# Two-layer decoder: attention, cross-attention, mixture of experts, Mamba and FFN

A Trainium2 kernel in Tile, and a series of changes to it. Each change is traced through the code, then its result is given.

The kernel keeps the 2048 token rows as sixteen `x` tiles in SBUF and adds each sublayer's result into them. In `l0_cross` a loop over batches runs eight score steps per batch; `outputs` trails `scores` by two steps, and the table `between` places the projections, the normalisation by row sums and the shared MoE work of other batches between them. TensorE instructions issued through `pin` keep program order, while ScalarE, VectorE and GPSIMD work may be reordered when it is ready. Every tag owns a fixed number of slots in its pool, and the first write of a new tile waits until the readers of an earlier tile have released a slot. Dependencies between engines are tracked per tile and turned into semaphores automatically.

## The inputs

The reference program's inputs, by name, type and shape:

~~~text
x: float32 [8, 256, 512]
ctx_2048: float32 [8, 256, 512]
mask_BxS2_ik0: int32 [8, 256]
L0_attn_w_qkv: float32 [1536, 512]
L0_attn_w_out: float32 [512, 512]
L0_attn_w_c1: float32 [128, 512]
L0_attn_w_c2: float32 [1, 128]
L0_xattn_Wq: float32 [512, 512]
L0_xattn_bq: float32 [512]
L0_xattn_Wk: float32 [512, 512]
L0_xattn_bk: float32 [512]
L0_xattn_Wv: float32 [512, 512]
L0_xattn_bv: float32 [512]
L0_xattn_Wo: float32 [512, 512]
L0_xattn_bo: float32 [512]
L0_xattn_ln_gamma: float32 [512]
L0_xattn_ln_beta: float32 [512]
L0_xattn_residual_scale: float32 []
L0_ffn_gate_weight: float32 [64, 512]
L0_ffn_Wg: float32 [64, 352, 512]
L0_ffn_Wu: float32 [64, 352, 512]
L0_ffn_Wd: float32 [64, 512, 352]
L0_ffn_Sg: float32 [704, 512]
L0_ffn_Su: float32 [704, 512]
L0_ffn_Sd: float32 [512, 704]
L1_attn_in_proj_w: float32 [1284, 512]
L1_attn_conv_w: float32 [768, 4]
L1_attn_conv_b: float32 [768]
L1_attn_dt_bias: float32 [4]
L1_attn_A_log: float32 [4]
L1_attn_D: float32 [4]
L1_attn_norm_w: float32 [512]
L1_attn_out_proj_w: float32 [512, 512]
L1_xattn_gamma: float32 []
L1_ffn_Wr: float32 [512, 8]
L1_ffn_br: float32 [8]
L1_ffn_W1: float32 [512, 2048]
L1_ffn_b1: float32 [2048]
L1_ffn_W2: float32 [2048, 512]
L1_ffn_b2: float32 [512]
L1_ffn_A1: float32 [8, 16, 512]
L1_ffn_B1: float32 [8, 2048, 16]
L1_ffn_A2: float32 [8, 16, 2048]
L1_ffn_B2: float32 [8, 512, 16]
~~~

## The kernel

This version passes the check below. Parts that the changes do not touch are left out, as marked.

~~~python
from contextlib import ExitStack
import numpy as np
import concourse.bass as bass
from concourse import mybir
F32 = mybir.dt.float32
I32 = mybir.dt.int32
U32 = mybir.dt.uint32
U8 = mybir.dt.uint8
BF16 = mybir.dt.bfloat16
AF = mybir.ActivationFunctionType
ALU = mybir.AluOpType
AX = mybir.AxisListType
PSUM = bass.MemoryType.PSUM
DRAM = bass.MemoryType.DRAM
P = 128
B, S, D = 8, 256, 512
T = B * S
NT = T // P
HC = D // P
LN_EPS = 1e-5
HD = 32
SCALE = HD**-0.5
NEG = -1e30
E0, M0, CAP, TOPK, NG, TG = 64, 352, 192, 6, 8, 3
MS, MB = 704, 118
EXPERT_BLOCKS = ((0, 128), (128, 112), (240, 112))
NSLOT = E0 * CAP
NSC = NSLOT // P
BAD = 16384
NH1, NST = 4, 128
E1, F1, R1 = 8, 2048, 16
LORA = 2.0
CONST_W = {
# ... lines 34 to 37 left out
NORM_W = {"sel": 56, "spread": HC * P}
COL_W = {"bq": 4, "bk": 4, "conv_b": 6, "conv_w": 24, "norm_w": 4, "b1": 16, "end": 1}
ROW_W = {
# ... lines 41 to 43 left out
SMALL_W = {"gate": HC * E0, "wr": HC * E1, "wdt": HC * NH1}
FFN_W = {"a1": HC * P, "b2l": D}
def offsets(widths):
    at, out = 0, {}
    for name, w in widths.items():
        out[name] = (at, at + w)
        at += w
    return out
class Decoder:
    def __init__(self, ctx, tc, a, out):
        self.tc, self.nc, self.a, self.out = tc, tc.nc, a, out
        self.cpool = ctx.enter_context(tc.tile_pool(name="const", bufs=1))
        self.xpool = ctx.enter_context(tc.tile_pool(name="x", bufs=1))
        self.wpool = ctx.enter_context(tc.tile_pool(name="w", bufs=8))
        self.dram = ctx.enter_context(tc.tile_pool(name="dram", bufs=1, space=DRAM))
    def pool(self, name, bufs=2):
        return self.tc.tile_pool(name=name, bufs=bufs, reuse_waits="tile")
    def psum(self, name):
        return self.tc.tile_pool(name=name, bufs=1, space=PSUM, reuse_waits="tile")
    def bank(self, tag):
        return self.ps.tile([P, 512], F32, tag=tag, name=tag, bufs=4 if tag == "sc" else 2)
    def weight(self, src, n, w, rows=P):
        t = self.wpool.tile([P, 2048], F32, tag="w", name="w")
        v = t[:rows, : n * w].rearrange("p (n w) -> p n w", n=n)
        self.nc.sync.dma_start(v, src)
        return v
    def pin(self, ins):
        return self.tc.keep_in_program_order(ins)
    def mm(self, out, lhs, rhs, start=True, stop=True):
        self.pin(self.nc.tensor.matmul(out, lhs, rhs, start=start, stop=stop))
    def load_constants(self):
        nc, a = self.nc, self.a
        c = self.cpool.tile([P, sum(CONST_W.values())], F32, name="c_const")
# ... lines 77 to 80 left out
        for i in range(NT):
            t = self.xpool.tile([P, D], F32, name=f"x{i}")
            nc.sync.dma_start(t, a["x"][i * P : (i + 1) * P, :])
            self.x.append(t)
        c = self.cpool.tile([P, sum(COL_W.values())], F32, name="c_cols")
        nc.sync.dma_start(c, a["cols"])
        self.col = {k: c[:, lo:hi] for k, (lo, hi) in offsets(COL_W).items()}
        c = self.cpool.tile([P, sum(ROW_W.values())], F32, name="c_rows")
        nc.sync.dma_start(c, a["rows"].partition_broadcast(P))
        self.row = {k: c[:, lo:hi] for k, (lo, hi) in offsets(ROW_W).items()}
        c = self.cpool.tile([P, sum(SMALL_W.values())], F32, name="c_small")
        nc.sync.dma_start(c, a["small"])
        self.small = {k: c[:, lo:hi] for k, (lo, hi) in offsets(SMALL_W).items()}
        self.nhalf = self.cpool.tile([P, 16], F32, name="c_nhalf")
        nc.vector.memset(self.nhalf, -0.5)
    def stage_constants(self, pool, name, widths):
        c = pool.tile([P, sum(widths.values())], F32, name=name)
        self.nc.sync.dma_start(c, self.a[name])
        return {k: c[:, lo:hi] for k, (lo, hi) in offsets(widths).items()}
    def rsqrt(self, pool, v, eps, tag):
        nc = self.nc
        n = v.shape[1]
        e = pool.tile([P, n], F32, tag=tag + "e", name=tag + "e")
        nc.vector.tensor_scalar(e, v, eps, None, ALU.add)
        r = pool.tile([P, n], F32, tag=tag + "r", name=tag + "r")
        nc.gpsimd.tensor_tensor(r, e, self.nhalf[:, :n], ALU.pow)
        return r
    def layernorm(self, pool, src, dst=None):
        nc = self.nc
        st = pool.tile([P, 6], F32, tag="ln_st", name="ln_st")
        nc.vector.bn_stats(st, src)
        mv = pool.tile([P, 2], F32, tag="ln_mv", name="ln_mv")
        nc.vector.bn_aggr(mv, st)
        r = self.rsqrt(pool, mv[:, 1:2], LN_EPS, "ln")
        if dst is None:
            dst = pool.tile([P, D], F32, tag="xn", name="xn", bufs=3)
        nc.vector.tensor_scalar(dst, src, mv[:, 0:1], r, ALU.subtract, ALU.mult)
        return dst
    def transpose(self, src, dst, n=HC):
        nc = self.nc
        t = self.bank("pt")
        for c in range(n):
            nc.tensor.transpose(t[:, c * P : (c + 1) * P], src[:, c * P : (c + 1) * P], self.ident)
        nc.any.tensor_copy(dst, t[:, : n * P].rearrange("p (c t) -> p c t", c=n))
    def project(self, out, lhs, rhs, n=HC):
        for c in range(n):
            self.nc.tensor.matmul(out, lhs(c), rhs(c), start=c == 0, stop=c == n - 1)
    def nan_clean(self, pool, src, tag, late=False, bufs=2):
        nc = self.nc
        shape = list(src.shape)
        fin = pool.tile(shape, U8, tag="fin", name="fin")
        nc.vector.tensor_scalar(fin, src, 0.0, 0.0, ALU.mult, ALU.is_equal)
        pos = pool.tile(shape, F32, tag="pos", name="pos", bufs=1)
        nc.gpsimd.tensor_scalar(pos, src, 0.0, 1e4, ALU.max, ALU.min)
        got = pool.tile(shape, F32, tag=tag, name=tag, bufs=bufs)
        nc.vector.tensor_scalar(got, src, 0.0, -1e4, ALU.min, ALU.max)
        (nc.gpsimd if late else nc.vector).tensor_tensor(got, got, pos, ALU.add)
        nc.vector.copy_predicated(got, fin, src)
        return got
    def diag(self, pool, r, n, tag="dg"):
        d = pool.tile([P, n, P], F32, tag=tag, name=tag, bufs=3)
        self.nc.gpsimd.tensor_tensor(
            d,
            self.ident.unsqueeze(1).to_broadcast([P, n, P]),
            r.unsqueeze(2).to_broadcast([P, n, P]),
            ALU.mult,
        )
        return d
    def l0_attention(self):
        nc, a = self.nc, self.a
        LEAD = 10
        W = 3 * P // 2
# ... lines 153 to 160 left out
        with ExitStack() as ctx:
# ... lines 162 to 164 left out
            bank = lambda: ps.tile([P, D], F32, tag="mm", name="mm", bufs=2)
            identb = one.tile([P, P], BF16, name="identb")
            nc.vector.tensor_copy(identb, self.ident)
            minus = one.tile([P, HC, P], BF16, name="minus")
# ... lines 169 to 174 left out
            def product(terms):
                for n, (out, lhs, rhs) in enumerate(terms):
                    self.mm(out, lhs, rhs, start=n == 0, stop=n == len(terms) - 1)
            def open_mm(out, lhs, rhs, start, stop):
                self.pin(nc.tensor.matmul(out, lhs, rhs, start=start, stop=stop, skip_group_check=True))
            def normal(b):
                made[b]["xn"] = [self.layernorm(pool, self.x[2 * b + i]) for i in range(2)]
            def turn(b):
                xnT = pool.tile([P, HC, S], F32, tag="xnT", name="xnT")
                for i, xn in enumerate(made[b]["xn"]):
                    t = bank()
                    for c in range(HC):
                        blk = slice(c * P, (c + 1) * P)
                        self.pin(nc.tensor.transpose(t[:, blk], xn[:, blk], self.ident))
                    nc.scalar.copy(xnT[:, :, i * P : (i + 1) * P], t.rearrange("p (c t) -> p c t", c=HC))
                made[b]["xnT"] = xnT
            def features(b, name, o):
                w = wq if name == "q" else wk
                t = bank()
                for h in range(2):
                    n = 2 * o + h
                    product([
                        (t[:, half(h)], w[:, c, n * P : (n + 1) * P], made[b]["xnT"][:, c, :])
                        for c in range(HC)
                    ])
                two = lambda v: v.rearrange("p (h t) -> p h t", h=2)
                twice = lambda v: v.unsqueeze(1).to_broadcast([P, 2, S])
                got = pool.tile([P, D], F32, tag=f"{name}{o}", name=f"{name}{o}", bufs=3)
                nc.scalar.copy(got, t)
                turned = pool.tile([P, D], F32, tag="turned", name="turned")
                nc.vector.stream_shuffle(turned, got, pairs)
                nc.gpsimd.tensor_tensor(two(got), two(got), twice(cos), ALU.mult)
                nc.gpsimd.tensor_tensor(two(turned), two(turned), twice(sin), ALU.mult)
                nc.vector.tensor_tensor(got, got, turned, ALU.add)
                made[b][f"{name}{o}"] = got
            def values(b, i):
                t = bank()
                product([(t, made[b]["xnT"][:, c, i * P : (i + 1) * P], wv[:, c, :]) for c in range(HC)])
                v = made[b][f"v{i}"] = pool.tile([P, D], F32, tag=f"v{i}", name=f"v{i}", bufs=3)
                nc.scalar.copy(v, t)
            def step(n):
# ... lines 216 to 218 left out
                if b1 < B:
                    g, h = divmod(s1, 2)
                    q, k, o = made[b1][f"q{g // 2}"], made[b1][f"k{g // 2}"], g % 2 * S
                    sc = ps.tile([P, 2, D], F32, tag="s", name="s")
# ... lines 223 to 225 left out
                if 0 <= n and b2 < B:
# ... lines 227 to 229 left out
                    st = ps.tile([P, 2, D], F32, tag="st", name="st")
# ... lines 231 to 236 left out
                if b1 < B:
                    if s1 == 0:
                        made[b1]["m"] = pool.tile([P, 2, 4, HC], F32, tag="m", name="m", bufs=6)
                    g, h = divmod(s1, 2)
                    for j in (2 * h, 2 * h + 1):
                        for i, (lo, hi) in enumerate(((0, P), (P, P + W))):
                            seen = pool.tile([P, W], F32, tag="seen", name="seen")
# ... lines 244 to 249 left out
                if 0 <= n and b2 < B:
# ... lines 251 to 256 left out
                    if h == 1:
                        made[b2][g] = pool.tile([P, 4, W + P], F32, tag="e", name="e", bufs=3)
# ... lines 259 to 261 left out
            def split(b):
                parts = pool.tile([P, 2, P], BF16, tag="parts", name="parts")
# ... lines 264 to 266 left out
                for n in range(3):
                    at = cols[:, :, :, n : n + 3 * HC : 3]
                    nc.vector.tensor_copy(at, m)
                    if n < 2:
                        rest = pool.tile([P, 2, 4, HC], F32, tag="m", name="m", bufs=6)
# ... lines 272 to 274 left out
            def turn_maxima(b):
                t = ps.tile([P, 2 * D], BF16, tag="mm", name="mt", bufs=2)
                for i in range(2):
                    self.pin(nc.tensor.transpose(t[:, i * P : (i + 1) * P], made[b]["parts"][:, i, :], identb))
                mT = made[b]["mT"] = pool.tile([P, S], BF16, tag="mT", name="mT")
                nc.scalar.copy(mT, t[:, :S])
            def outputs(b, g, which):
                w = made[b]
                e = w[g]
                if which == "acc":
                    if g % 2 == 0:
                        w["acc"] = ps.tile([P, D], F32, tag="acc", name="acc")
                    first, o, lhs = g % 2 == 0, g % 2 * S, lambda i, j: w[f"v{i}"][:, (4 * g + j) * HD : (4 * g + j + 1) * HD]
                else:
                    if g == 0:
                        w["sums"] = ps.tile([P, S], F32, tag="sums", name="sums")
# ... lines 291 to 297 left out
                if which == "acc" and g % 2 == 1:
                    w[f"o{g // 2}"] = o = pool.tile([P, D], F32, tag=f"o{g // 2}", name=f"o{g // 2}")
                    nc.scalar.copy(o, w["acc"])
                if which == "sums" and g == 3:
                    w["r"] = r = pool.tile([P, S], F32, tag="r", name="r")
                    nc.vector.reciprocal(r, w["sums"])
            def divide(b, o):
                w = made[b]
                t = bank()
                for h in range(2):
                    g = 2 * o + h
                    self.mm(t[:, half(h)], spread[:, g * P : (g + 1) * P], w["r"])
                nc.vector.tensor_tensor(w[f"o{o}"], w[f"o{o}"], t, ALU.mult)
            def result(b, i):
                w = made[b]
                t = bank()
                product([
                    (t, w[f"o{c // 2}"][:, c % 2 * S + i * P : c % 2 * S + (i + 1) * P], wo[:, c, :])
                    for c in range(HC)
                ])
                x = self.x[2 * b + i]
                nc.vector.tensor_tensor(x, x, t, ALU.add)
# ... lines 320 to 339 left out
    def l0_cross(self, front):
# ... lines 341 to 344 left out
        LO, HI = float(np.exp(np.float32(-50.0))), float(np.exp(np.float32(50.0)))
        head = lambda j: slice(j * HD, (j + 1) * HD)
        half = lambda h: slice(h * S, (h + 1) * S)
        with ExitStack() as ctx:
            one = ctx.enter_context(self.pool("b0c", 1))
            pool = ctx.enter_context(self.pool("b0"))
            ps = ctx.enter_context(self.psum("b0p"))
            bank = lambda: ps.tile([P, D], F32, tag="mm", name="mm", bufs=2)
            res = one.tile([P, 1], F32, name="res")
            nc.vector.tensor_scalar(res, self.row["res"], 0.0, 0.3, ALU.max, ALU.min)
            mi = one.tile([P, 2 * B], I32, name="mi")
            nc.sync.dma_start(mi, a["maskT"])
            upper = one.tile([P, 2 * B], F32, name="upper")
            nc.vector.tensor_copy(upper, mi)
            nc.vector.tensor_scalar(upper, upper, 0.5, HI, ALU.is_gt, ALU.mult)
            nc.vector.tensor_scalar(upper, upper, LO, None, ALU.max)
            at = self.stage_constants(one, "norm", NORM_W)
            sel, spread = at["sel"], at["spread"]
            made = {b: {} for b in range(B)}
            moe = front(one, pool, bank)
            def product(terms):
                for n, (out, lhs, rhs) in enumerate(terms):
                    self.mm(out, lhs, rhs, start=n == 0, stop=n == len(terms) - 1)
            def context(b):
                made[b]["ct"] = []
                for c in range(HC // 2):
                    t = pool.tile([P, 2 * S], F32, tag="raw", name="raw")
                    nc.sync.dma_start(
                        t.rearrange("p (c t) -> p c t", c=2),
                        a["ctxT"][2 * c * P : 2 * (c + 1) * P, half(b)].rearrange("(c p) t -> p c t", p=P),
                    )
                    made[b]["ct"].append(self.nan_clean(pool, t, f"ct{c}", True, 1))
            def normal(b):
                made[b]["xn"] = [pool.tile([P, D], F32, tag="xn", name="xn", bufs=3) for _ in range(2)]
                for i, xn in enumerate(made[b]["xn"]):
                    self.layernorm(pool, self.x[2 * b + i], xn)
            def turn(b):
                xnT = pool.tile([P, HC, S], F32, tag="xnT", name="xnT", bufs=1)
                for i, xn in enumerate(made[b]["xn"]):
                    t = bank()
                    for c in range(HC):
                        blk = slice(c * P, (c + 1) * P)
                        self.pin(nc.tensor.transpose(t[:, blk], xn[:, blk], self.ident))
                    nc.scalar.copy(xnT[:, :, i * P : (i + 1) * P], t.rearrange("p (c t) -> p c t", c=HC))
                made[b]["xnT"] = xnT
            def features(b, name, o):
                w, bias = (wq, "bq") if name == "q" else (wk, "bk")
                t = bank()
                raw = pool.tile([P, 2 * S], F32, tag="raw", name="raw")
                for h in range(2):
                    n = 2 * o + h
                    if name == "q":
                        src = [made[b]["xnT"][:, c, :] for c in range(HC)]
                    else:
                        src = [made[b]["ct"][c // 2][:, half(c % 2)] for c in range(HC)]
                    product([(t[:, half(h)], w[:, c, n * P : (n + 1) * P], src[c]) for c in range(HC)])
                for h in range(2):
                    n = 2 * o + h
                    nc.scalar.activation(
                        raw[:, half(h)], t[:, half(h)], AF.Identity, bias=self.col[bias][:, n : n + 1]
                    )
                made[b][f"{name}{o}"] = self.nan_clean(pool, raw, f"{name}{o}", True)
            def values(b, i):
                t = bank()
                ct = made[b]["ct"]
                product([
                    (t, ct[c // 2][:, c % 2 * S + i * P : c % 2 * S + (i + 1) * P], wv[:, c, :])
                    for c in range(HC)
                ])
                raw = pool.tile([P, D], F32, tag="raw", name="raw")
                nc.vector.tensor_tensor(raw, t, self.row["bv"], ALU.add)
                made[b][f"v{i}"] = self.nan_clean(pool, raw, f"v{i}", True)
            def scores(b, s):
                g, kc = divmod(s, 2)
                w, o = made[b], g % 2 * S
                q, k = w[f"q{g // 2}"], w[f"k{g // 2}"]
                if kc == 0:
                    w["st"] = ps.tile([P, 4, 2, S], F32, tag="st", name="st")
                st = w["st"]
                for j in range(4):
                    self.mm(st[:, j, kc, :], k[head(j), o + kc * P : o + (kc + 1) * P], q[head(j), o : o + S])
                e = pool.tile([P, 4, S], F32, tag="e", name="e", bufs=3)
                nc.scalar.activation(e, st[:, :, kc, :], AF.Exp, scale=SCALE)
                low = pool.tile([P, 4, S], F32, tag="low", name="low", bufs=1)
                nc.vector.tensor_scalar(low, e, 1.0, LO, ALU.min, ALU.max)
                nc.vector.scalar_tensor_tensor(e, e, 1.0, low, ALU.max, ALU.mult)
                nc.vector.tensor_scalar(e, e, upper[:, 2 * b + kc : 2 * b + kc + 1], None, ALU.min)
                w[s] = e
            def outputs(b, s):
                g, kc = divmod(s, 2)
                w = made[b]
                e = w.pop(s)
                if s % 4 == 0:
                    w["acc"] = ps.tile([P, D], F32, tag="acc", name="acc")
                if s == 0:
                    w["sums"] = ps.tile([P, S], F32, tag="sums", name="sums")
                for j in range(4):
                    h = slice((4 * g + j) * HD, (4 * g + j + 1) * HD)
                    self.mm(w["acc"][head(j), half(g % 2)], w[f"v{kc}"][:, h], e[:, j, :], kc == 0, kc == 1)
                for j in range(4):
                    self.mm(w["sums"][head(j), :], sel[:, 24 - 8 * g : 56 - 8 * g], e[:, j, :], s == 0, s == 7)
                if s % 4 == 3:
                    w[f"o{g // 2}"] = o = pool.tile([P, D], F32, tag=f"o{g // 2}", name=f"o{g // 2}", bufs=2 - g // 2)
                    nc.scalar.copy(o, w["acc"])
                if s == 7:
                    w["r"] = r = pool.tile([P, S], F32, tag="r", name="r", bufs=1)
                    nc.scalar.copy(r, w["sums"])
                    nc.vector.scalar_tensor_tensor(r, r, 1e-8, r, ALU.mult, ALU.add)
                    nc.vector.reciprocal(r, r)
            def divide(b, o):
                w = made[b]
                t = bank()
                for h in range(2):
                    g = 2 * o + h
                    self.mm(t[:, half(h)], spread[:, g * P : (g + 1) * P], w["r"])
                nc.vector.tensor_tensor(w[f"o{o}"], w[f"o{o}"], t, ALU.mult)
            def result(b, i):
                w = made[b]
                t = bank()
                product([
                    (t, w[f"o{c // 2}"][:, c % 2 * S + i * P : c % 2 * S + (i + 1) * P], wo[:, c, :])
                    for c in range(HC)
                ])
                raw = pool.tile([P, D], F32, tag="raw", name="raw")
                nc.vector.tensor_tensor(raw, t, self.row["bo"], ALU.add)
                d = self.nan_clean(pool, raw, "d")
                mu = pool.tile([P, 1], F32, tag="mu", name="mu")
                nc.scalar.activation(d, d, AF.Copy, scale=res, accum_out=mu)
                nc.vector.tensor_scalar(mu, mu, -1.0 / D, None, ALU.mult)
                nc.scalar.activation(d, d, AF.Identity, bias=mu)
                var = pool.tile([P, 1], F32, tag="var", name="var")
                nc.scalar.activation(raw, d, AF.Square, accum_out=var)
                nc.vector.tensor_scalar(var, var, 1.0 / D, None, ALU.mult)
                r = self.rsqrt(pool, var, LN_EPS, "ln")
                nc.scalar.activation(d, d, AF.Copy, scale=r)
                nc.gpsimd.tensor_tensor(d, d, self.row["ln_g"], ALU.mult)
                nc.gpsimd.tensor_tensor(d, d, self.row["ln_b"], ALU.add)
                x = self.x[2 * b + i]
                nc.gpsimd.tensor_tensor(x, x, d, ALU.add)
            context(0)
            normal(0)
            features(0, "k", 0)
            features(0, "k", 1)
            turn(0)
            for o in range(2):
                features(0, "q", o)
            for i in range(2):
                values(0, i)
            context(1)
            hidden = lambda m: [(-2 - m // 4, lambda b, m=m + i: moe["hidden"](b, m)) for i in range(2)]
            between = (
                [(1, lambda b: features(b, "k", 0)), *hidden(4)],
                [(1, lambda b: features(b, "k", 1)), (1, lambda b: values(b, 0))],
                [(-3, lambda b: moe["down"](b, 0)), (1, lambda b: values(b, 1)), (-2, moe["normal"])],
                [(-3, lambda b: moe["down"](b, 1)), (1, turn)],
                [(-1, lambda b: divide(b, 0)), (1, lambda b: features(b, "q", 0)), (-2, moe["turn"])],
                [(-1, lambda b: divide(b, 1)), (-2, moe["route"]), (1, lambda b: features(b, "q", 1)), (2, context)],
                [(-1, lambda b: result(b, 0)), *hidden(0), (-2, moe["slots"])],
                [(-1, lambda b: result(b, 1)), *hidden(2)],
            )
            for b in range(B + 3):
                for s in range(8):
                    if b < B:
                        scores(b, s)
                        if s == 1 and b + 1 < B:
                            normal(b + 1)
                    p = 8 * b + s - 2
                    if 0 <= p < 8 * B:
# ... lines 513 to 518 left out
    def l0_moe(self, outer):
        nc, a = self.nc, self.a
        xn_d = self.dram.tile([T, D], F32, name="xn_d")
        y_d = self.dram.tile([NSLOT, D], F32, name="y_d")
        keep = outer.enter_context(self.pool("c0k", 1))
        topw = keep.tile([P, NT, 8], F32, name="topw")
        read = keep.tile([P, TOPK, NT], I32, name="read")
        slots = keep.tile([P, NSC], I32, name="slots")
# ... lines 527 to 530 left out
        def combine(pool, b):
            for i in (2 * b, 2 * b + 1):
                for k in range(TOPK):
                    y = pool.tile([P, D], F32, tag="ye", name="ye", bufs=6)
                    nc.gpsimd.indirect_dma_start(
                        y, None, y_d, bass.IndirectOffsetOnAxis(ap=read[:, k, i : i + 1], axis=0)
                    )
                    nc.vector.scalar_tensor_tensor(
                        self.x[i], y, topw[:, i, k : k + 1], self.x[i], ALU.mult, ALU.add
                    )
        return combine
    def l0_front(self, one, pool, bank, xn_d, topw, read, slots):
# ... lines 543 to 546 left out
        for n, name in (("g", "Sg"), ("u", "Su")):
            for c in range(2):
                t = self.wpool.tile([P, 2048], F32, tag="w", name="w")
# ... lines 550 to 555 left out
        for m in range(4, n_m):
            sd.append(one.tile([P, D], F32, name=f"sd{m}")[: rows(m), :])
            nc.sync.dma_start(sd[m], a["Sd"][m * MB : m * MB + rows(m), :])
        maps = [self.dram.tile([NSLOT, 1], I32, name=f"map{k}_d") for k in range(2)]
        by_lane = lambda m: m.rearrange("(p i) o -> p (i o)", p=P)
        zero = one.tile([P, NSC], I32, name="zero")
# ... lines 562 to 564 left out
        tok = one.tile([P, NT], I32, name="tok")
        nc.gpsimd.iota(tok, [[P, NT]], base=0, channel_multiplier=1)
        token = one.tile([P, NT], F32, name="token")
        nc.vector.tensor_copy(token, tok)
        nc.vector.tensor_scalar(token, token, 1.0, None, ALU.add)
        cum = one.tile([P, E0], F32, name="cum")
        nc.vector.memset(cum, 0.0)
        late = one.tile([P, E0], F32, name="late")
        nc.vector.memset(late, 0.0)
        work = {}
        def normal(b):
            work[b] = {"xn": [self.layernorm(pool, self.x[2 * b + i]) for i in range(2)]}
            for i, xn in enumerate(work[b]["xn"]):
                nc.sync.dma_start(xn_d[(2 * b + i) * P : (2 * b + i + 1) * P, :], xn)
        def turn(b):
            xnT = work[b]["xnT"] = pool.tile([P, HC, S], F32, tag="mT", name="mT", bufs=1)
            for i, xn in enumerate(work[b]["xn"]):
                t = bank()
                for c in range(HC):
                    blk = slice(c * P, (c + 1) * P)
                    self.pin(nc.tensor.transpose(t[:, blk], xn[:, blk], self.ident))
                nc.scalar.copy(xnT[:, :, i * P : (i + 1) * P], t.rearrange("p (c t) -> p c t", c=HC))
        def route(b):
# ... lines 588 to 594 left out
            w["topi"] = topi = pool.tile([P, 2, 8], F32, tag="topi", name="topi")
            w["sel"] = self.l0_choose(pool, lo, topw[:, 2 * b : 2 * b + 2, :], topi)
        def slot(b):
            w = work[b]
            t = bank()
            pos = pool.tile([P, 2, E0], F32, tag="pos_e", name="pos_e", bufs=1)
# ... lines 601 to 608 left out
            past = pool.tile([P, 2, E0], F32, tag="past", name="past", bufs=1)
# ... lines 610 to 615 left out
            hit = pool.tile([P, 4, S], F32, tag="low", name="hit", bufs=1)
# ... lines 617 to 622 left out
            both = pool.tile([P, 2, TOPK], F32, tag="both", name="both")
            nc.vector.tensor_reduce(both, hit, AX.X, ALU.add)
            code = pool.tile([P, 2, TOPK], I32, tag="code", name="code")
# ... lines 626 to 636 left out
        def lanes(code, shape, tag, n=P):
            new = lambda name: pool.tile(shape, I32, tag=tag + name, name=tag + name)[:n]
            lane, col, write, far = (new(name) for name in ("lane", "col", "write", "far"))
            nc.vector.tensor_scalar(lane, code, P - 1, None, ALU.bitwise_and)
            nc.vector.tensor_scalar(col, code, 7, P - 1, ALU.logical_shift_right, ALU.bitwise_and)
            nc.vector.scalar_tensor_tensor(write, lane, float(NSC), col, ALU.mult, ALU.add)
            nc.vector.tensor_scalar(far, code, BAD, None, ALU.bitwise_and)
            nc.vector.tensor_tensor(write, write, far, ALU.add)
            return write
        def last():
# ... lines 647 to 649 left out
            who = pool.tile([P, 1], F32, tag="who", name="who")
            nc.vector.tensor_reduce(who[:E0], t[:E0, P : 2 * P], AX.X, ALU.max)
            nc.vector.tensor_scalar(who[:E0], who[:E0], -1.0, None, ALU.add)
            tok = pool.tile([P, 1], I32, tag="whoi", name="whoi")
            nc.vector.tensor_copy(tok[:E0], who[:E0])
            at = pool.tile([P, 1], F32, tag="at", name="at")
            nc.vector.tensor_scalar(at[:E0], t[:E0, :1], float(CAP), float(BAD), ALU.is_lt, ALU.mult)
            nc.vector.tensor_scalar(at[:E0], at[:E0], self.col["end"][:E0], None, ALU.add)
            code = pool.tile([P, 1], I32, tag="whoc", name="whoc")
# ... lines 659 to 664 left out
            parts = [pool.tile([P, NSC], I32, tag=f"part{k}", name=f"part{k}", bufs=1) for k in range(2)]
# ... lines 666 to 668 left out
        def hidden(b, m):
            w = work[b]
            if m == 0:
                w["hT"] = pool.tile([P, n_m, S], F32, tag="hT", name="hT", bufs=1)
            n = rows(m)
            t = bank()
            for h, name in enumerate("gu"):
                for c in range(HC):
                    self.mm(
                        t[:n, h * S : (h + 1) * S], up[name][c // 2][:, c % 2, m * MB : m * MB + n],
                        w["xnT"][:, c, :], c == 0, c == HC - 1,
                    )
            act = pool.tile([P, S], F32, tag="act", name="act")
            nc.scalar.activation(act[:n], t[:n, :S], AF.Silu)
            nc.vector.tensor_tensor(w["hT"][:n, m, :], act[:n], t[:n, S:], ALU.mult)
        def down(b, i):
            t = bank()
            for m in range(n_m):
                self.mm(t, work[b]["hT"][: rows(m), m, i * P : (i + 1) * P], sd[m], m == 0, m == n_m - 1)
            x = self.x[2 * b + i]
            nc.vector.tensor_tensor(x, x, t, ALU.add)
# ... lines 690 to 693 left out
    def softmax(self, pool, logits, n, tag):
        nc = self.nc
        m = pool.tile([P, 1], F32, tag=tag + "m", name=tag + "m")
        nc.vector.tensor_reduce(m, logits, AX.X, ALU.max, negate=True)
        e = pool.tile([P, n], F32, tag=tag + "x", name=tag + "x")
        s = pool.tile([P, 1], F32, tag=tag + "s", name=tag + "s")
        nc.scalar.activation(e, logits, AF.Exp, bias=m, accum_out=s)
        r = pool.tile([P, 1], F32, tag=tag + "r", name=tag + "r")
# ... lines 702 to 704 left out
    def l0_choose(self, pool, logits, topw, topi):
# ... lines 706 to 708 left out
        new = lambda tag, w, dt=F32: pool.tile([P, 2, w], dt, tag=tag, name=tag, bufs=1)
# ... lines 710 to 746 left out
    def l0_experts(self, pool, xn_d, slots, y_d):
        nc, a = self.nc, self.a
        state = {}
        def gather(pair, n):
            w = state.setdefault(pair, {})
            if n == 0:
                w["xgT"] = pool.tile([P, HC, 2 * CAP], F32, tag="xgT", name="xgT")
            xg = pool.tile([P, D], F32, tag="xg", name="xg", bufs=6)
# ... lines 755 to 758 left out
            w[n] = xg
        def turn(pair, n):
            w = state[pair]
            t = self.bank("pt")
            for c in range(HC):
                blk = slice(c * P, (c + 1) * P)
                self.pin(nc.tensor.transpose(t[:, blk], w[n][:, blk], self.ident))
            nc.any.tensor_copy(w["xgT"][:, :, n * P : (n + 1) * P], t.rearrange("p (c t) -> p c t", c=HC))
        def load(pair, h):
# ... lines 768 to 771 left out
            t = self.wpool.tile([P, 2048], F32, tag="w", name="w")
# ... lines 773 to 775 left out
            w["a", h] = pool.tile([P, 3, CAP], F32, tag="aT", name="aT", bufs=4)
        def hidden(pair, h, m):
            w = state[pair]
            lo, n_m = EXPERT_BLOCKS[m]
            ps = self.bank("sc")
            for n, src in enumerate(("g", "u")):
                for c in range(HC):
                    self.mm(
                        ps[:n_m, n * S : n * S + CAP], w[src, h][:, c, lo : lo + n_m],
                        w["xgT"][:, c, h * CAP : (h + 1) * CAP], c == 0, c == HC - 1,
                    )
            act = pool.tile([P, CAP], F32, tag="act", name="act", bufs=3)
            nc.scalar.activation(act[:n_m], ps[:n_m, :CAP], AF.Silu)
            nc.vector.tensor_tensor(w["a", h][:n_m, m, :], act[:n_m], ps[:n_m, S : S + CAP], ALU.mult)
        def first(pair, h):
            w = state[pair]
            ps = self.bank("mm")
            for m, (_, n_m) in enumerate(EXPERT_BLOCKS):
                self.mm(ps, w["a", h][:n_m, m, :P], w["d", h][:n_m, m, :], m == 0, m == 2)
            e = 2 * pair + h
            y = pool.tile([P, D], F32, tag="yo", name="yo", bufs=4)
            nc.any.tensor_copy(y, ps)
            nc.sync.dma_start(y_d[e * CAP : e * CAP + P, :], y)
        def last(pair):
# ... lines 800 to 807 left out
            y = pool.tile([P, D], F32, tag="yo", name="yo", bufs=4)
# ... lines 809 to 835 left out
    def l1_mamba(self, combine):
# ... lines 837 to 846 left out
        with ExitStack() as ctx:
# ... lines 848 to 850 left out
            bank = lambda tag: ps.tile([P, D], F32, tag=tag, name=tag, bufs=4 if tag == "sc" else 2)
            ea = one.tile([P, NH1], F32, name="ea")
            nc.scalar.activation(ea, self.row["A_log"], AF.Exp)
            made = {b: {} for b in range(B)}
            def product(terms):
                for n, (out, lhs, rhs) in enumerate(terms):
                    self.mm(out, lhs, rhs, start=n == 0, stop=n == len(terms) - 1)
            def normal(b):
                made[b]["xn"] = [self.layernorm(pool, self.x[2 * b + i]) for i in range(2)]
            def turn(b):
                xnT = made[b]["xnT"] = pool.tile([P, HC, S], F32, tag="xnT", name="xnT")
                for i, xn in enumerate(made[b]["xn"]):
                    t = bank("pt")
                    for c in range(HC):
                        blk = slice(c * P, (c + 1) * P)
                        self.pin(nc.tensor.transpose(t[:, blk], xn[:, blk], self.ident))
                    nc.scalar.copy(xnT[:, :, i * P : (i + 1) * P], t.rearrange("p (c t) -> p c t", c=HC))
            def convolve(b, o):
                w = made[b]
                if o == 0:
                    w["xbc"] = pool.tile([P, 6, S], F32, tag="xbc", name="xbc")
                    w["cin"] = pool.tile([P, 6, S + 3], F32, tag="cin", name="cin")
# ... lines 873 to 882 left out
                for h in range(2):
                    n = 2 * o + h
                    tap = lambda k: self.col["conv_w"][:, 4 * n + k : 4 * n + k + 1]
                    acc = pool.tile([P, S], F32, tag="acc", name="acc", bufs=3)
# ... lines 887 to 892 left out
            def gate(b, i):
                w = made[b]
                t = bank("mm")
                product([(t, w["xnT"][:, c, i * P : (i + 1) * P], wz[:, c, :]) for c in range(HC)])
                z = w["z", i] = pool.tile([P, D], F32, tag=f"z{i}", name=f"z{i}")
                nc.scalar.activation(z, t, AF.Silu)
            def steps(b):
# ... lines 900 to 907 left out
                w["dA"] = pool.tile([P, 2, NH1], F32, tag="dA", name="dA")
# ... lines 909 to 911 left out
            def begin(b, i):
                w = made[b]
                tok = slice(i * P, (i + 1) * P)
                xb = pool.tile([P, 2, P], F32, tag="xb", name="xb")
# ... lines 916 to 920 left out
                tri = pool.tile(wide, F32, tag="tri", name="tri", bufs=1)
# ... lines 922 to 926 left out
                mT = pool.tile(wide, F32, tag="mT", name="mT")
                nc.vector.tensor_tensor(mT, heads(gram), each(self.le), ALU.mult)
                L = pool.tile(wide, F32, tag="L", name="L", bufs=1)
                nc.scalar.activation(L, heads(seg), AF.Exp)
                xdt = pool.tile(wide, F32, tag="xdt", name="xdt")
                nc.gpsimd.tensor_tensor(xdt, each(xb[:, 0, :]), across(w["dt"][:, i, :]), ALU.mult)
                nc.gpsimd.tensor_tensor(mT, mT, L, ALU.mult)
                y = pool.tile(wide, F32, tag="y", name="y")
# ... lines 935 to 937 left out
                dec = pool.tile([P, NH1], F32, tag="dec", name="dec")
                nc.scalar.activation(dec, pc[:, :NH1], AF.Exp)
                if i == 0:
                    left = pool.tile(wide, F32, tag="left", name="left", bufs=1)
# ... lines 942 to 944 left out
            def scan(b, i):
# ... lines 946 to 948 left out
                if i == 0:
                    pst = bank("sc")
                    self.mm(pst, w["bs"], w["left"].rearrange("p h n -> p (h n)"))
                    w["state"] = pool.tile(wide, F32, tag="state", name="state", bufs=1)
# ... lines 953 to 957 left out
                if i == 1:
# ... lines 959 to 961 left out
                    off = pool.tile(wide, F32, tag="off", name="off", bufs=1)
# ... lines 963 to 965 left out
                ms = pool.tile([P, NH1], F32, tag="ms", name="ms")
                sq = pool.tile([P, P], F32, tag="sq", name="sq")
# ... lines 968 to 971 left out
            def scale(b, i):
                y = made[b]["chunk", i][2]
                nc.vector.tensor_tensor(y, y, across(made[b]["gn", i]), ALU.mult)
            def flip(b, i):
                w = made[b]
                y = w["chunk", i][2]
                t = bank("pt")
                for h in range(NH1):
                    self.pin(nc.tensor.transpose(t[:, h * P : (h + 1) * P], y[:, h, :], self.ident))
                yT = w["yT", i] = pool.tile(wide, F32, tag="yT", name="yT")
                nc.vector.tensor_tensor(yT, heads(t), across(self.col["norm_w"]), ALU.mult)
            def result(b, i):
                yT = made[b]["yT", i]
                t = bank("mm")
                product([(t, yT[:, c, :], wo[:, c, :]) for c in range(HC)])
                x = self.x[2 * b + i]
                nc.vector.tensor_tensor(x, x, t, ALU.add)
# ... lines 989 to 998 left out
    def softplus(self, pool, ps):
        nc = self.nc
        t = lambda tag: pool.tile([P, 2, NH1], F32, tag=tag, name=tag)
# ... lines 1002 to 1017 left out
    def l1_cross(self):
        nc, a = self.nc, self.a
        LEAD = 12
        with ExitStack() as ctx:
# ... lines 1022 to 1024 left out
            identb = one.tile([P, P], BF16, name="identb")
            nc.vector.tensor_copy(identb, self.ident)
            minus = one.tile([P, P], BF16, name="minus")
# ... lines 1028 to 1032 left out
            def begin(u):
                b, i = divmod(u, 2)
                if i == 0:
                    vTs[b] = pool.tile([P, HC, S], F32, tag="vT", name="vT", bufs=3)
# ... lines 1037 to 1039 left out
                k = pool.tile([P, D], F32, tag="k", name="k", bufs=4)
                nc.sync.dma_start(k, a["ctx"][b * S + i * P : b * S + (i + 1) * P, :])
                q = pool.tile([P, D], F32, tag="q", name="q", bufs=4)
                self.layernorm(pool, self.x[2 * b + i], q)
                m = pool.tile([P, HC, 4], F32, tag="m", name="m", bufs=6)
                unit[u] = dict(q=q, k=k, m=m, e={})
            def first(g):
                w, c, h = unit[g // 8], g % 8 // 2, g % 2
                got = []
                for j in (2 * h, 2 * h + 1):
                    sc = ps.tile([P, D], F32, tag="s", name="s", bufs=3)
                    self.mm(sc, w["q"][head(j), c * P : (c + 1) * P], w["k"][head(j), :])
                    got.append((w["m"][:, c, j : j + 1], sc))
                return got
            def split(u):
                parts = pool.tile([P, HC, P], BF16, tag="parts", name="parts")
# ... lines 1056 to 1058 left out
                for n in range(3):
                    nc.vector.tensor_copy(cols[:, :, :, n], m)
                    if n < 2:
                        rest = pool.tile([P, HC, 4], F32, tag="m", name="m", bufs=6)
# ... lines 1063 to 1065 left out
            def turn(u):
                t = ps.tile([P, 2 * D], BF16, tag="s", name="mt", bufs=3)
                for c in range(HC):
                    self.pin(nc.tensor.transpose(t[:, c * P : (c + 1) * P], unit[u]["parts"][:, c, :], identb))
                mT = pool.tile([P, D], BF16, tag="mT", name="mT")
                nc.scalar.copy(mT, t[:, :D])
                unit[u]["mT"] = mT
            def second(t):
                w, kc, h = unit[t // 8], t % 8 // 2, 1 - t % 2
                if h == 1:
                    w["e"][kc] = pool.tile([P, 4, D], F32, tag="e", name="e", bufs=3)
                got = []
                for j in (2 * h, 2 * h + 1):
                    st = ps.tile([P, D], F32, tag="st", name="st", bufs=3)
# ... lines 1080 to 1085 left out
            def outputs(u, kc, which):
                w = unit[u]
                b, i = divmod(u, 2)
                if kc == 0:
                    w[which] = ps.tile([P, D if which == "acc" else P], F32, tag=which, name=which)
# ... lines 1091 to 1102 left out
            def end(u):
                w = unit.pop(u)
                acc = pool.tile([P, D], F32, tag="o", name="o")
                nc.scalar.activation(acc, w["acc"], AF.Copy, scale=self.row["gamma"])
                r = pool.tile([P, P], F32, tag="r", name="r")
                nc.vector.reciprocal(r, w["sums"])
                ending[u] = acc, r
            def quotient(u):
                acc, r = ending.pop(u)
                t = ps.tile([P, D], F32, tag="s", name="rb", bufs=3)
# ... lines 1113 to 1115 left out
                rb = pool.tile([P, D], F32, tag="rb", name="rb")
# ... lines 1117 to 1144 left out
    def l1_ffn(self):
        nc, a = self.nc, self.a
        NF = F1 // P
        G = 2 * P
# ... lines 1149 to 1153 left out
        with ExitStack() as ctx:
            one = ctx.enter_context(self.pool("f0c", 1))
            pool = ctx.enter_context(self.pool("f0"))
            b1 = one.tile([P, F1], F32, name="b1l")
            nc.sync.dma_start(b1, a["B1"])
            a2 = one.tile([P, NF, P], F32, name="a2l")
# ... lines 1160 to 1162 left out
            b2 = one.tile([P, D], F32, name="b2")
            nc.sync.dma_start(b2, a["b2"].partition_broadcast(P))
            for g in range(T // G):
                xnT = pool.tile([P, HC, G], F32, tag="xnT", name="xnT")
                hot = [pool.tile([P, G], F32, tag=f"hot{k}", name=f"hot{k}") for k in range(2)]
                wts = [pool.tile([P, G], F32, tag=f"wts{k}", name=f"wts{k}") for k in range(2)]
                wsum = pool.tile([P, 2], F32, tag="wsum", name="wsum")
# ... lines 1170 to 1177 left out
                for k in range(2):
                    t = pool.tile([P, G], F32, tag=f"t1{k}", name=f"t1{k}")
                    nc.vector.scalar_tensor_tensor(t, ps[:, :G], LORA, hot[k], ALU.mult, ALU.mult)
                    t1.append(t)
                mix = pool.tile([P, NF, G], F32, tag="mix", name="mix", bufs=1)
                pt2 = [self.bank("pt") for _ in range(2)]
                for f in range(NF):
# ... lines 1185 to 1187 left out
                    base = pool.tile([P, G], F32, tag="base", name="base")
                    nc.any.tensor_copy(base, ps[:, :G])
                    got = []
                    for k in range(2):
                        ps = self.bank("sc")
                        nc.tensor.matmul(ps[:, :G], b1[:, cols], t1[k], start=True, stop=True)
                        h = pool.tile([P, G], F32, tag=f"h{k}", name=f"h{k}")
# ... lines 1195 to 1201 left out
                for k in range(2):
                    t = pool.tile([P, G], F32, tag=f"t2{k}", name=f"t2{k}", bufs=1)
# ... lines 1204 to 1218 left out
    def l1_route(self, pool, xnT, hot, wts, wsum, tok):
# ... lines 1220 to 1223 left out
        lg = pool.tile([P, E1], F32, tag="lg", name="lg")
        nc.vector.tensor_tensor(lg, ps[:, :E1], self.row["br"], ALU.add)
        probs = self.softmax(pool, lg, E1, "r1")
        top = pool.tile([P, 8], F32, tag="top", name="top")
        nc.vector.max(top, probs)
        ti = pool.tile([P, 8], U32, tag="ti", name="ti")
        nc.vector.max_index(ti, top, probs)
        tf = pool.tile([P, 8], F32, tag="tf", name="tf")
        nc.vector.tensor_copy(tf, ti)
        nc.vector.tensor_tensor(wsum, top[:, 0:1], top[:, 1:2], ALU.add)
        for k in range(2):
            oh = pool.tile([P, E1, R1], F32, tag="oh", name="oh")
# ... lines 1236 to 1279 left out
def layouts(i):
    c = np.ascontiguousarray
    along = lambda v, w=1: v.reshape(-1, P, w).transpose(1, 0, 2).reshape(P, -1)
    feats = lambda w: w.reshape(HC, P, -1).transpose(1, 0, 2).reshape(P, -1)
    flat = lambda v: np.reshape(v, (1, -1))
    ctx = i["ctx_2048"].reshape(T, D)
    proj = i["L1_attn_in_proj_w"].T
    cols = {
        "bq": along(i["L0_xattn_bq"]), "bk": along(i["L0_xattn_bk"]),
        "conv_b": along(i["L1_attn_conv_b"]), "conv_w": along(i["L1_attn_conv_w"], 4),
        "norm_w": along(i["L1_attn_norm_w"]), "b1": along(i["L1_ffn_b1"]),
        "end": np.arange(1, P + 1, dtype=np.float32)[:, None] * CAP - 1,
    }
    rows = {
# ... lines 1294 to 1321 left out
def kernel(**inputs):
# ... lines 1323 to 1328 left out
    for name, v in given.items():
        arrays[f"in_{name}"] = v
        aps[name] = nc.dram_tensor(f"in_{name}", v.shape, mybir.dt.from_np(v.dtype), kind="ExternalInput").ap()
    out = nc.dram_tensor("out", (T, D), F32, kind="ExternalOutput").ap()
# ... lines 1333 to 1337 left out
~~~

## The check

Each version is built for the chip and then run in the instruction-level simulator with its race detector on. The run must end, and the outputs must be finite and agree with the reference within bounds. A version can fail by a data race (a PSUM bank conflict among them), a semaphore race, a deadlock, NaN or inf, wrong values, a read of memory that it has not written, or a refusal by the build. The simulator fills memory that was never written with NaN and refuses most reads of bytes that still belong to an earlier tile. Tile gives a tile its slot at its first write; tiles of one tag take their slots in the order in which the code first writes them, while other ready work may be reordered; a deadlock over slots is found when the kernel is built.

## Change 1, to the kernel above

~~~diff
--- before.py
+++ after.py
@@ -434,21 +434,29 @@
                 g, kc = divmod(s, 2)
                 w = made[b]
                 e = w.pop(s)
-                if s % 4 == 0:
+                if kc == 0:
                     w["acc"] = ps.tile([P, D], F32, tag="acc", name="acc")
-                if s == 0:
-                    w["sums"] = ps.tile([P, S], F32, tag="sums", name="sums")
-                for j in range(4):
-                    h = slice((4 * g + j) * HD, (4 * g + j + 1) * HD)
-                    self.mm(w["acc"][head(j), half(g % 2)], w[f"v{kc}"][:, h], e[:, j, :], kc == 0, kc == 1)
-                for j in range(4):
-                    self.mm(w["sums"][head(j), :], sel[:, 24 - 8 * g : 56 - 8 * g], e[:, j, :], s == 0, s == 7)
-                if s % 4 == 3:
-                    w[f"o{g // 2}"] = o = pool.tile([P, D], F32, tag=f"o{g // 2}", name=f"o{g // 2}", bufs=2 - g // 2)
-                    nc.scalar.copy(o, w["acc"])
+                acc = w["acc"]
+                for n, lhs in enumerate((
+                    lambda j: w[f"v{kc}"][:, (4 * g + j) * HD : (4 * g + j + 1) * HD],
+                    lambda j: sel[:, 24 - 8 * g : 56 - 8 * g],
+                )):
+                    for j in range(4):
+                        self.pin(nc.tensor.matmul(
+                            acc[head(j), half(n)], lhs(j), e[:, j, :], start=kc == 0 and n == 0, stop=kc == 1,
+                            skip_group_check=True,
+                        ))
+                if kc == 1:
+                    if g % 2 == 0:
+                        w[f"o{g // 2}"] = pool.tile([P, D], F32, tag=f"o{g // 2}", name=f"o{g // 2}", bufs=2 - g // 2)
+                    nc.scalar.copy(w[f"o{g // 2}"][:, half(g % 2)], acc[:, :S])
+                    if g == 0:
+                        w["r"] = pool.tile([P, S], F32, tag="r", name="r")
+                        nc.scalar.copy(w["r"], acc[:, S:])
+                    else:
+                        nc.vector.tensor_tensor(w["r"], w["r"], acc[:, S:], ALU.add)
                 if s == 7:
-                    w["r"] = r = pool.tile([P, S], F32, tag="r", name="r", bufs=1)
-                    nc.scalar.copy(r, w["sums"])
+                    r = w["r"]
                     nc.vector.scalar_tensor_tensor(r, r, 1e-8, r, ALU.mult, ALU.add)
                     nc.vector.reciprocal(r, r)
             def divide(b, o):
~~~

Each head group now accumulates its outputs and its row sums in the two halves of one `acc` tile, and `r` and the `o` tiles are filled group by group. Two things are to be checked: whether the `start` flags make each half of `acc` begin afresh and then accumulate, and whether the single slot of `o1` is free for its earlier first write.

Each matmul writes 32 partitions, one quadrant, and 256 columns, half of the 2 KiB `acc` bank. At `kc == 0` the four `n == 0` matmuls carry `start=True`. By the PSUM page of the Trainium skill, each clears the written-bits of the whole bank in its quadrant and sets those of its own columns. The `n == 1` matmuls, pinned behind them without `start`, find columns 256 to 511 clear and overwrite. At `kc == 1` all those bits are set, so both halves accumulate.

The first write of `o1` moves from `s == 7` to `s == 5`. By `p = 8 * b + s - 2` this falls in step 7 of the pass, where `result(b, 1)` of the batch before reads the old `o1` last. That `result` needs old `o` tiles, `wo` and an `mm` bank, nothing from the new copy. The next `acc` matmuls, which wait for the copy, come one step later, behind `result`. `r`, now first written at `s == 1`, has two slots, so the previous `r`, read by `divide` until step 5, blocks nothing.

Verdict: it passes the check.

Result: the version passed the check.

## Change 2, on top of change 1

~~~diff
--- before.py
+++ after.py
@@ -125,16 +125,14 @@
     def project(self, out, lhs, rhs, n=HC):
         for c in range(n):
             self.nc.tensor.matmul(out, lhs(c), rhs(c), start=c == 0, stop=c == n - 1)
-    def nan_clean(self, pool, src, tag, late=False, bufs=2):
+    def nan_clean(self, pool, src, tag, bufs=2):
         nc = self.nc
         shape = list(src.shape)
         fin = pool.tile(shape, U8, tag="fin", name="fin")
         nc.vector.tensor_scalar(fin, src, 0.0, 0.0, ALU.mult, ALU.is_equal)
-        pos = pool.tile(shape, F32, tag="pos", name="pos", bufs=1)
-        nc.gpsimd.tensor_scalar(pos, src, 0.0, 1e4, ALU.max, ALU.min)
         got = pool.tile(shape, F32, tag=tag, name=tag, bufs=bufs)
-        nc.vector.tensor_scalar(got, src, 0.0, -1e4, ALU.min, ALU.max)
-        (nc.gpsimd if late else nc.vector).tensor_tensor(got, got, pos, ALU.add)
+        nc.vector.tensor_scalar(got, src, 1e4, -1e4, ALU.min, ALU.max)
+        nc.vector.scalar_tensor_tensor(got, src, 0.0, got, ALU.max, ALU.min)
         nc.vector.copy_predicated(got, fin, src)
         return got
     def diag(self, pool, r, n, tag="dg"):
@@ -349,7 +347,7 @@
             one = ctx.enter_context(self.pool("b0c", 1))
             pool = ctx.enter_context(self.pool("b0"))
             ps = ctx.enter_context(self.psum("b0p"))
-            bank = lambda: ps.tile([P, D], F32, tag="mm", name="mm", bufs=2)
+            bank = lambda: ps.tile([P, D], F32, tag="mm", name="mm", bufs=3)
             res = one.tile([P, 1], F32, name="res")
             nc.vector.tensor_scalar(res, self.row["res"], 0.0, 0.3, ALU.max, ALU.min)
             mi = one.tile([P, 2 * B], I32, name="mi")
@@ -373,7 +371,7 @@
                         t.rearrange("p (c t) -> p c t", c=2),
                         a["ctxT"][2 * c * P : 2 * (c + 1) * P, half(b)].rearrange("(c p) t -> p c t", p=P),
                     )
-                    made[b]["ct"].append(self.nan_clean(pool, t, f"ct{c}", True, 1))
+                    made[b]["ct"].append(self.nan_clean(pool, t, f"ct{c}", 1))
             def normal(b):
                 made[b]["xn"] = [pool.tile([P, D], F32, tag="xn", name="xn", bufs=3) for _ in range(2)]
                 for i, xn in enumerate(made[b]["xn"]):
@@ -403,7 +401,7 @@
                     nc.scalar.activation(
                         raw[:, half(h)], t[:, half(h)], AF.Identity, bias=self.col[bias][:, n : n + 1]
                     )
-                made[b][f"{name}{o}"] = self.nan_clean(pool, raw, f"{name}{o}", True)
+                made[b][f"{name}{o}"] = self.nan_clean(pool, raw, f"{name}{o}")
             def values(b, i):
                 t = bank()
                 ct = made[b]["ct"]
@@ -413,7 +411,7 @@
                 ])
                 raw = pool.tile([P, D], F32, tag="raw", name="raw")
                 nc.vector.tensor_tensor(raw, t, self.row["bv"], ALU.add)
-                made[b][f"v{i}"] = self.nan_clean(pool, raw, f"v{i}", True)
+                made[b][f"v{i}"] = self.nan_clean(pool, raw, f"v{i}")
             def scores(b, s):
                 g, kc = divmod(s, 2)
                 w, o = made[b], g % 2 * S
~~~

`nan_clean` loses `late` and the `pos` tile, clamping instead with two vector instructions on `got`, its callers are adapted, and `mm` gets three slots. Two things are to be checked: whether the two clamps leave 0 for NaN and plus or minus 1e4 for the infinities, and whether `st`, `acc` and three `mm` tiles fit in the PSUM banks.

The first instruction computes max(min(src, 1e4), -1e4) and the second min(max(src, 0.0), got). For plus infinity they give 1e4, then min(inf, 1e4) = 1e4. For minus infinity they give -1e4, then min(0, -1e4) = -1e4. For NaN, where min or max returns the number beside it, as the replaced `nc.vector.tensor_scalar(got, src, 0.0, -1e4, ALU.min, ALU.max)` also took for granted, they give 1e4, then min(0, 1e4) = 0. In these three cases `src * 0.0` is not 0, so `fin` is 0 and `copy_predicated` leaves `got`. Any finite element has `fin` 1 and is copied from `src`.

`st` is `[P, 4, 2, S]` in F32, 8192 bytes per partition or four banks. `acc` takes one, since the version it starts from keeps the row sums in its second half. Three `mm` tiles take three, which makes eight of eight banks.

In the calls, `context` passes 1 as fourth argument, now `bufs`; `features` and `values` pass nothing and keep two slots as before.

Verdict: it passes the check.

Result: the version passed the check.

## Change 3, on top of change 1

~~~diff
--- before.py
+++ after.py
@@ -93,6 +93,9 @@
         self.small = {k: c[:, lo:hi] for k, (lo, hi) in offsets(SMALL_W).items()}
         self.nhalf = self.cpool.tile([P, 16], F32, name="c_nhalf")
         nc.vector.memset(self.nhalf, -0.5)
+        self.low = self.cpool.tile([P, 1], F32, name="c_low")
+        nc.vector.memset(self.low, -3e38)
+        nc.vector.tensor_scalar(self.low, self.low, 10.0, None, ALU.mult)
     def stage_constants(self, pool, name, widths):
         c = pool.tile([P, sum(widths.values())], F32, name=name)
         self.nc.sync.dma_start(c, self.a[name])
@@ -349,7 +352,7 @@
             one = ctx.enter_context(self.pool("b0c", 1))
             pool = ctx.enter_context(self.pool("b0"))
             ps = ctx.enter_context(self.psum("b0p"))
-            bank = lambda: ps.tile([P, D], F32, tag="mm", name="mm", bufs=2)
+            bank = lambda: ps.tile([P, D], F32, tag="mm", name="mm", bufs=3)
             res = one.tile([P, 1], F32, name="res")
             nc.vector.tensor_scalar(res, self.row["res"], 0.0, 0.3, ALU.max, ALU.min)
             mi = one.tile([P, 2 * B], I32, name="mi")
@@ -403,7 +406,7 @@
                     nc.scalar.activation(
                         raw[:, half(h)], t[:, half(h)], AF.Identity, bias=self.col[bias][:, n : n + 1]
                     )
-                made[b][f"{name}{o}"] = self.nan_clean(pool, raw, f"{name}{o}", True)
+                made[b][f"{name}{o}"] = self.nan_clean(pool, raw, f"{name}{o}")
             def values(b, i):
                 t = bank()
                 ct = made[b]["ct"]
~~~

A constant `self.low` is computed from -3e38 times 10, `mm` gets three slots in `l0_cross`, and `features` lets `nan_clean` do its add on the vector engine. Two things are to be checked: whether three `mm` tiles fit in PSUM beside `st` and `acc`, and whether the vector add to `got` is ordered after the GPSIMD write of single-slot `pos` and before its reuse.

`st` holds 4 x 2 x 256 F32 values, 8192 bytes per partition, which is four banks of 2 KiB. `acc` is one bank, and the row sums of the version it starts from live in its second half. With three `mm` tiles, `b0p` asks for 4 + 1 + 3 = 8 banks, all that a partition has and no more.

In `features` GPSIMD writes `pos`, the vector engine writes `got`, and the vector engine now adds the two. The add names `pos` as an input, so the tracked dependency makes it wait for the GPSIMD write. `pos` has `bufs=1`; the next call's first write to it waits until this add has read it. The add itself needs only its own `pos` and `got`, and the tags `q0` to `k1` have two slots, one for the running batch and one for the next. Nothing earlier waits for a later `pos`.

`self.low` overflows to -inf, but the name is new with this diff. Its one reader is the in-place multiply, which reads the finite -3e38.

Verdict: it passes the check.

Result: the version passed the check.

## Change 4, to the kernel above

~~~diff
--- before.py
+++ after.py
@@ -130,11 +130,9 @@
         shape = list(src.shape)
         fin = pool.tile(shape, U8, tag="fin", name="fin")
         nc.vector.tensor_scalar(fin, src, 0.0, 0.0, ALU.mult, ALU.is_equal)
-        pos = pool.tile(shape, F32, tag="pos", name="pos", bufs=1)
-        nc.gpsimd.tensor_scalar(pos, src, 0.0, 1e4, ALU.max, ALU.min)
         got = pool.tile(shape, F32, tag=tag, name=tag, bufs=bufs)
-        nc.vector.tensor_scalar(got, src, 0.0, -1e4, ALU.min, ALU.max)
-        (nc.gpsimd if late else nc.vector).tensor_tensor(got, got, pos, ALU.add)
+        nc.vector.tensor_scalar(got, src, 1e4, -1e4, ALU.min, ALU.max)
+        nc.vector.scalar_tensor_tensor(got, src, 0.0, got, ALU.max, ALU.min)
         nc.vector.copy_predicated(got, fin, src)
         return got
     def diag(self, pool, r, n, tag="dg"):
~~~

`nan_clean` drops the `pos` tile and its GPSIMD clamp, and builds `got` with two vector instructions, while the `late` parameter stays in the signature without use. Two things are to be checked: whether the two instructions give 0 for NaN and plus or minus 1e4 for the infinities, and whether the second may read and write `got` in place after the first.

For `src` = +inf the first instruction gives min(inf, 1e4) = 1e4, and max with -1e4 keeps it; the second gives max(inf, 0.0) = inf, then min with `got` = 1e4. For -inf the first gives -1e4 and the second min(0, -1e4) = -1e4. For NaN the replaced lines reached 0 because min or max with a number returns the number; by that rule `got` is 1e4, then min(0, 1e4) = 0. Elements with `fin` 1 are overwritten by `copy_predicated` with `src`.

The second instruction reads and writes the same full `got` tile, so each element is an input to itself only and no output position overlaps a different input. It follows a write of `got` on the same engine; the VectorE page of the Trainium skill says program order alone does not make that read safe, but the dependency tracked on `got` inserts the wait. Both inputs start at partition 0.

Callers still bind: `nan_clean(pool, t, f"ct{c}", True, 1)` gives `late` True and `bufs` 1. Dropping `pos` frees one 2 KiB slot.

Verdict: it passes the check.

Result: the version passed the check.

## Change 5, on top of change 2

~~~diff
--- before.py
+++ after.py
@@ -411,7 +411,7 @@
                 ])
                 raw = pool.tile([P, D], F32, tag="raw", name="raw")
                 nc.vector.tensor_tensor(raw, t, self.row["bv"], ALU.add)
-                made[b][f"v{i}"] = self.nan_clean(pool, raw, f"v{i}")
+                made[b][f"v{i}"] = self.nan_clean(pool, raw, f"v{i}", True)
             def scores(b, s):
                 g, kc = divmod(s, 2)
                 w, o = made[b], g % 2 * S
~~~

`values` now passes `True` as the fourth positional argument of `nan_clean`, which is `bufs`. Two things are to be checked: whether the slots of `v0` and `v1` let `values(b + 1, i)` be written while `outputs(b, s)` still has reads to make, and whether `raw`, `fin` and `mm` slots come free in time for the pinned matmul order to advance.

The signature is `nan_clean(self, pool, src, tag, bufs=2)`, so `True` binds to `bufs` and counts as 1: `v0` and `v1` have one slot each. In pass 0, `between` calls `values` for batch 1 in steps 1 and 2. Batch 0's `v0` is read by `outputs` at s = 0, 2, 4 and 6, its `v1` at 1, 3, 5 and 7. By `p = 8 * b + s - 2`, s = 6 comes in pass 1, step 0, after `scores(1, 0)`. The first write to `got` for `v0` must wait until then, and that for `v1` until `outputs(0, 7)` one step later.

While they wait, each call's `raw` is still to be read by the clamps and `copy_predicated`. The two `raw` slots and two `fin` slots stay held. In step 4, `features` for `q0` of batch 1 fills an `mm` tile, but its activation finds no `raw` slot, so that `q0` is never written. `scores(1, 0)` needs it, and its matmuls are pinned ahead of `outputs(0, 6)`.

The circle is closed: `v0` waits for `outputs(0, 6)`, that for `scores(1, 0)`, that for `q0`, that for `raw`, and `raw` for `v0` and `v1`. The third `mm` slot breaks no link of it.

Verdict: it deadlocks.

Result: the version deadlocked.

~~~text
DeadlockException: Deadlock detected!
Tile w_8480 (needed by I-8481, InstDMACopy from kernel.py::68) is waiting for a slot of tag 'w' (without tag= or offset=, a tile's tag is its name) of pool 'w' (bufs=8); all of that tag's slots are held by w_3464, w_3466, w_3468, w_3470, w_3491, w_3494, w_3497, w_3500.
Tile v0_3771 (needed by I-3772, InstTensorScalarPtr from kernel.py::134) is waiting for a slot of tag 'v0' (without tag= or offset=, a tile's tag is its name) of pool 'b0' (bufs=1); all of that tag's slots are held by v0_3652.
Tile v1_3804 (needed by I-3805, InstTensorScalarPtr from kernel.py::134) is waiting for a slot of tag 'v1' (without tag= or offset=, a tile's tag is its name) of pool 'b0' (bufs=1); all of that tag's slots are held by v1_3665.
[cut]
~~~

## Change 6, on top of change 2

~~~diff
--- before.py
+++ after.py
@@ -93,6 +93,9 @@
         self.small = {k: c[:, lo:hi] for k, (lo, hi) in offsets(SMALL_W).items()}
         self.nhalf = self.cpool.tile([P, 16], F32, name="c_nhalf")
         nc.vector.memset(self.nhalf, -0.5)
+        self.low = self.cpool.tile([P, 1], F32, name="c_low")
+        nc.vector.memset(self.low, -3e38)
+        nc.vector.tensor_scalar(self.low, self.low, 10.0, None, ALU.mult)
     def stage_constants(self, pool, name, widths):
         c = pool.tile([P, sum(widths.values())], F32, name=name)
         self.nc.sync.dma_start(c, self.a[name])
@@ -131,8 +134,8 @@
         fin = pool.tile(shape, U8, tag="fin", name="fin")
         nc.vector.tensor_scalar(fin, src, 0.0, 0.0, ALU.mult, ALU.is_equal)
         got = pool.tile(shape, F32, tag=tag, name=tag, bufs=bufs)
-        nc.vector.tensor_scalar(got, src, 1e4, -1e4, ALU.min, ALU.max)
-        nc.vector.scalar_tensor_tensor(got, src, 0.0, got, ALU.max, ALU.min)
+        nc.vector.tensor_scalar(got, src, -1e4, 1e4, ALU.max, ALU.min)
+        nc.vector.scalar_tensor_tensor(got, src, self.low, got, ALU.is_ge, ALU.mult)
         nc.vector.copy_predicated(got, fin, src)
         return got
     def diag(self, pool, r, n, tag="dg"):
~~~

A constant `self.low` is computed from -3e38 times 10, and `nan_clean` now clamps `src` into `got` and multiplies it by the result of comparing `src` with `self.low`. Two things are to be checked: whether `self.low` holds a value that an input of -inf still satisfies under `is_ge`, and whether a NaN input leaves `got` finite and the product zero.

`nc.vector.memset(self.low, -3e38)` fills the `[P, 1]` tile `c_low`, and the next line multiplies it by 10.0. The product -3e39 lies beyond the finite fp32 range of about 3.4e38, so all 128 elements become -inf. As a comparison this serves its purpose: -inf >= -inf is true, the factor is 1, and -1e4 survives.

A NaN in `src` compares false, so the factor is 0. With a max or min that returns the number beside a NaN, `got` is a finite bound and the product is zero. The values would come out as meant.

What decides is the operand itself. `context(0)` calls `nan_clean`, whose `nc.vector.scalar_tensor_tensor(got, src, self.low, got, ALU.is_ge, ALU.mult)` reads `c_low` as its per-partition scalar, and every partition supplies -inf, whatever `src` holds. The check fails a version by inf, so the run ends on the read of `c_low`. Only the simulator's rule is broken: in fp32 terms the comparison is well defined, and a chip would not be harmed.

Verdict: it produces NaN or inf.

Result: the version produced NaN or inf.

~~~text
NonfiniteError: c_low_108 has 128 nonfinite elements, 100%
~~~
